# A change to a kernel

A Trainium2 kernel in raw Bass. Each change is traced through the code before it is run; then its result is given, and at the end why.

## The inputs

The reference program's inputs, by name, type and shape:

~~~text
x: float32 [16, 256, 512]
ctx_2048: float32 [16, 256, 512]
L0_attn_wq: float32 [512, 2048]
L0_attn_wk: float32 [512, 2048]
L0_attn_wv: float32 [512, 2048]
L0_attn_wo: float32 [2048, 512]
L0_xattn_gamma: float32 []
L0_ffn_router_w: float32 [512, 16]
L0_ffn_router_b: float32 [16]
L0_ffn_expert_w: float32 [512, 512]
L0_ffn_expert_b: float32 [512]
~~~

## The kernel

This version passes the check below. Parts that the changes do not touch are left out, as marked.

~~~python
import concourse.bass as bass
from concourse import mybir
from contextlib import ExitStack
import numpy as np
F32 = mybir.dt.float32
F32R = mybir.dt.float32r
BF16 = mybir.dt.bfloat16
I32 = mybir.dt.int32
ALU = mybir.AluOpType
ACT = mybir.ActivationFunctionType
AX = mybir.AxisListType
P = 128
B, L, D = 16, 256, 512
TILES = B * L // P
TB = L // P
CB = D // P
# ... lines 17 to 22 left out
XH, XD = 8, 32
XPT = P // XD
# ... lines 25 to 51 left out
def layer_norm_1(nc, x, w_all, xt, cst, wts):
# ... lines 53 to 56 left out
    with ctx:
        def sb(name, shape, dt):
            return ctx.enter_context(nc.sbuf_tensor(name, shape, dt))
        def sem(name):
            return ctx.enter_context(nc.semaphore(name))
# ... lines 62 to 83 left out
        def _(sp):
            def load_x(i):
                sp.dma_start(x_all[:, i * per:(i + 1) * per, :], xv[:, i * per:(i + 1) * per, :]).then_inc(s_x[i], 16)
# ... lines 87 to 89 left out
            load_x(0)
            load_w(0, 0)
            load_w(1, 1)
            for i in range(1, QUARTERS):
                load_x(i)
# ... lines 95 to 129 left out
        def _(dve):
            def stats(t):
                nc.vector.bn_stats(bn[:, t, :], x_all[:, t, :]).then_inc(s_bn, 1)
            def normed(n):
# ... lines 134 to 145 left out
            for i in range(QUARTERS):
# ... lines 147 to 153 left out
                normed(i * per)
                normed(i * per + 1)
                if i + 1 < QUARTERS:
                    dve.wait_ge(s_x[i + 1], 16)
                for n in range(i * per, (i + 1) * per):
                    if n + 2 < (i + 1) * per:
                        normed(n + 2)
# ... lines 161 to 191 left out
def self_attention(nc, x, w_all, rope, xt, x1, mv2, cst, wts):
    ident, identb, mask = cst["ident"], cst["identb"], cst["mask"]
    ctx = ExitStack()
    with ctx:
# ... lines 196 to 199 left out
        def sem(name):
            return ctx.enter_context(nc.semaphore(name))
# ... lines 202 to 226 left out
        s_xi, s_xo = sem("a_xi"), sem("a_xo")
# ... lines 228 to 284 left out
        def _(sp):
# ... lines 286 to 294 left out
            def load_xio(u):
                src = xv if u < PAIRS else x1
                for b in range(2):
                    sp.dma_start(xio[:, b, :, :], src[2 * (u % PAIRS) + b]).then_inc(s_xi, 16)
# ... lines 299 to 306 left out
            for s in range(0, LAST + 1):
                u, k = s // SLOTS, s % SLOTS
                for part in converted(s):
                    load_raw(*part)
# ... lines 311 to 322 left out
        def _(pool):
# ... lines 324 to 336 left out
            for s in range(FIRST, LAST + 1):
                if s - 1 in at and at[s - 1][0] in "QK":
                    turn_add(*at[s - 1])
                for part in converted(s):
                    w_rest(*part)
        @block.tensor
        def _(pe):
# ... lines 344 to 372 left out
            def out_projection(u, i):
# ... lines 374 to 378 left out
                for h in range(HG):
                    for k, (o, w) in enumerate(((ohi, whi), (ohi, wlo), (olo, whi))):
# ... lines 381 to 428 left out
        def _(act):
            def v_evac(u, i):
# ... lines 431 to 457 left out
            for s in range(0, LAST + 1):
                if s - 1 in at and at[s - 1][0] == "V":
                    v_evac(*at[s - 1][1:])
# ... lines 461 to 467 left out
                for part in converted(s):
                    w_round(*part)
        @block.vector
        def _(dve):
# ... lines 472 to 486 left out
            def residual(u, i):
                dve.wait_ge(s_xi, 32 * (u + 1))
                n = number["O", u, i]
                dve.wait_ge(s_blk, n + 1)
                row = xio[:, i // 2, i % 2, :]
                nc.vector.tensor_tensor(row, PJ[n % 3][:, :], row, ALU.add).then_inc(s_x1, 1)
                if u >= UNITS - PAIRS:
                    k = 4 * (u - (UNITS - PAIRS)) + i
                    dve.wait_ge(s_x1, 4 * u + i + 1)
                    nc.vector.bn_stats(bn[:, i, :], row).then_inc(s_bn, 1)
                    dve.wait_ge(s_bn, 2 * k + 1)
                    nc.vector.bn_aggr(mv2[:, k, :], bn[:, i, :]).then_inc(s_bn, 1)
            def maxima(a):
                dve.wait_ge(s_sc, a + 1)
                for t in range(TB):
                    lo, hi = (0, P) if t == 0 else (P, 3 * P)
                    nc.vector.tensor_reduce(nmx[:, a % 4, t:t + 1], SC[a % 2][:, lo:hi], AX.X, ALU.max,
                                            negate=True).then_inc(s_nmx, 1)
            def normalise(a):
                dve.wait_ge(s_exp, 2 * a + 2)
                nc.vector.reciprocal(rinv[:, a % 4, :], rsum[:, a % 4, :]).then_inc(s_ri, 1)
                dve.wait_ge(s_ri, a + 1)
                for t in range(TB):
                    lo, hi = (0, P) if t == 0 else (P, 3 * P)
                    nc.vector.tensor_scalar(pr[:, a % 4, lo:hi], pr[:, a % 4, lo:hi], rinv[:, a % 4, t:t + 1], None,
                                            ALU.mult).then_inc(s_pr, 1)
            def o_rest(u, h):
                dve.wait_ge(s_ohi, HG * u + h + 1)
                nc.vector.tensor_tensor(olo[:, h, :], OB[h % 2][:, :], ohi[:, h, :].bitcast(F32),
                                        ALU.subtract).then_inc(s_olo, 1)
            dve.wait_ge(s_trig, 16)
            for s in range(FIRST, LAST + 1):
                if s - 1 in at:
                    kind, u, i = at[s - 1]
                    if kind in "QK":
                        rope_mul(kind, u, i)
                    elif kind == "O":
                        residual(u, i)
                for ahead, h in REST_AT.get(s % SLOTS, ()):
                    if 0 <= s // SLOTS + ahead < UNITS:
                        o_rest(s // SLOTS + ahead, h)
                if s % 2 == 0 and 0 <= s // 2 < STEPS:
                    maxima(s // 2)
                if s % 2 and 0 <= (s - 1) // 2 < STEPS:
                    normalise((s - 1) // 2)
            dve.wait_ge(s_bn, 2 * TILES)
def cross_attention(nc, x1, ctx_in, gamma, sq, sk, mv2, mv3, x2, cst):
    ident = cst["ident"]
    ctx = ExitStack()
    with ctx:
        def sb(name, shape, dt):
            return ctx.enter_context(nc.sbuf_tensor(name, shape, dt))
        def pb(name):
            return ctx.enter_context(nc.psum_tensor(name, [P, 512], F32))
        def sem(name):
            return ctx.enter_context(nc.semaphore(name))
        PARTS = 3
        KS = PARTS * XD
        KM = KS + 2
        AHEAD = 6
        RING = 5
        STACKS = 3
        STEPS = CB * TILES
        gam = sb("gam", [P, 1], F32)
        tmp = sb("rs_tmp2", [P, 2, TILES], F32)
        rstd = sb("rstd2", [P, TILES], F32)
        shift = sb("shift2", [P, TILES], F32)
        cin = sb("cin", [P, 4, D], F32)
        xn = sb("xn2", [P, D], F32)
        qp = sb("qp", [P, 2, D], F32R)
        kp = sb("kp", [P, 2, D], F32R)
        qst = [sb(f"qst{i}", [P, XPT, D], F32R) for i in range(STACKS)]
        kst = [sb(f"kst{i}", [P, XPT, D], F32R) for i in range(STACKS)]
        vt = sb("vt", [P, 2, CB, P], F32)
        prt = [sb(f"xprt{i}", [P, XPT, D], F32) for i in range(RING)]
        nmx = sb("xnmx", [P, 2, XPT * CB], F32)
        mhi = sb("xmhi", [XPT * CB, P], F32R)
        mlo = sb("xmlo", [XPT * CB, P], F32R)
        ones = sb("xones", [P, XD], F32)
        rq = sb("xrq", [P, CB * XPT], F32)
        rrep = sb("xrrep", [P, CB, P], F32)
        osb = [sb(f"xosb{i}", [P, D], F32) for i in range(2)]
        ssb = sb("xssb", [P, D], F32)
        onm = sb("xonm", [P, D], F32)
        bn = sb("bn3", [P, 6], F32)
        SC = [pb(f"xsc{i}") for i in range(2)]
        ST = [pb(f"xst{i}") for i in range(2)]
        MX = pb("xmx")
        OB = pb("xob")
        SU = pb("xsu")
        VB = pb("xvb")
        s_shift = sem("x_shift")
        s_gam, s_var, s_sqrt, s_step = sem("x_gam"), sem("x_var"), sem("x_sqrt"), sem("x_step")
        s_xi = [sem(f"x_xi{i}") for i in range(4)]
        s_ci = [sem(f"x_ci{i}") for i in range(4)]
        s_qn, s_qhi, s_qlo = sem("x_qn"), sem("x_qhi"), sem("x_qlo")
        s_khi, s_klo = sem("x_khi"), sem("x_klo")
        s_qw, s_kw = sem("x_qw"), sem("x_kw")
        s_st = [sem(f"x_st{i}") for i in range(STACKS)]
        s_row = [sem(f"x_row{i}") for i in range(STACKS)]
        s_ones = sem("x_ones")
        s_sc, s_mx = sem("x_sc"), sem("x_mx")
        s_mt, s_mhi, s_mlo = sem("x_mt"), sem("x_mhi"), sem("x_mlo")
        s_vt, s_vte = sem("x_vt"), sem("x_vte")
        s_ts, s_exp = sem("x_ts"), sem("x_exp")
        s_pv, s_add, s_su = sem("x_pv"), sem("x_add"), sem("x_su")
        s_oe, s_se = sem("x_oe"), sem("x_se")
        s_sq, s_ri, s_rr, s_rt = sem("x_sq"), sem("x_ri"), sem("x_rr"), sem("x_rt")
        s_on, s_x2, s_bn = sem("x_on"), sem("x_x2"), sem("x_bn")
        block = ctx.enter_context(nc.Block())
        cv = ctx_in.rearrange("b (t p) d -> (b t) p d", p=P)
        x1v = x1.rearrange("b p t d -> b t p d")
        FIRST, LAST = -4 * CB, CB * (TILES + 2) + 3
        def tile(n):
            return 0 <= n < TILES
# ... lines 602 to 616 stand in the diff
                sp.wait_ge(s_qw, 16 * m + 16)
                sp.wait_ge(s_kw, 16 * m + 16)
                if m >= STACKS:
                    sp.wait_ge(s_ts, 16 * (m - STACKS) + 16)
                qv = sq[m % 2].rearrange("h (j r) d -> h r j d", j=XPT)
                kv = sk[m % 2].rearrange("h (j r) d -> h r j d", j=XPT)
                for c in range(PARTS):
# ... lines 624 to 651 stand in the diff
            def pair_sum(n, k):
                s = CB * n + 2 * k
                a, b = prt[s % RING], prt[(s + 1) % RING]
                pool.wait_ge(s_pv, s + 1)
                for h in range(XPT):
                    pool.wait_ge(s_exp, 4 * (s + 1) + h + 1)
                    nc.gpsimd.tensor_tensor(a[:, h, :], a[:, h, :], b[:, h, :], ALU.add).then_inc(s_add, 1)
            def residual(n):
                pool.wait_ge(s_on, n + 1)
                nc.gpsimd.tensor_tensor(x2[:, n, :], onm[:, :], x2[:, n, :], ALU.add).then_inc(s_x2, 1)
            for i in range(STACKS):
# ... lines 663 to 677 stand in the diff
                m, h = g // CB, g % CB
                if h == 0 and q == 0:
                    pe.wait_ge(s_st[m % STACKS], 16 * 2 * PARTS * (m // STACKS + 1))
                if 4 * g + q >= 2:
                    pe.wait_ge(s_mx, 4 * g + q - 1)
                nc.tensor.matmul(SC[q % 2][:, :], qst[m % STACKS][0:KS, h, q * P:(q + 1) * P],
                                 kst[m % STACKS][0:KS, h, :], start=True, stop=True).then_inc(s_sc, 1)
            def transposed_scores(s, h):
                n, c = s // CB, s % CB
                if c == 0 and h == 0:
                    pe.wait_ge(s_row[n % STACKS], 32 * (n // STACKS + 1))
                if 4 * s + h >= 2:
                    pe.wait_ge(s_exp, 4 * s + h - 1)
                nc.tensor.matmul(ST[h % 2][:, :], kst[n % STACKS][0:KM, h, c * P:(c + 1) * P],
                                 qst[n % STACKS][0:KM, h, :], start=True, stop=True).then_inc(s_ts, 1)
            def weigh(s):
                n, c = s // CB, s % CB
                pe.wait_ge(s_exp, 4 * s + 4)
                pe.wait_ge(s_vte, n + 1)
                if c == 0:
                    pe.wait_ge(s_oe, n)
                for h in range(XPT):
                    rows = slice(XD * h, XD * (h + 1))
                    last = nc.tensor.matmul(OB[rows, :], vt[:, n % 2, c, rows], prt[s % RING][:, h, :],
                                            start=(c == 0), stop=(c == CB - 1))
                last.then_inc(s_pv, 1)
            def sums(n, k):
                pe.wait_ge(s_add, XPT * (2 * n + k + 1))
                if k == 0:
                    pe.wait_ge(s_se, n)
                for h in range(XPT):
                    rows = slice(XD * h, XD * (h + 1))
                    last = nc.tensor.matmul(SU[rows, :], ones[:, :], prt[(CB * n + 2 * k) % RING][:, h, :],
                                            start=(k == 0), stop=(k == 1))
                last.then_inc(s_su, 1)
            def values(n):
                pe.wait_ge(s_ci[n % 4], 16 * (n // 4 + 1))
                if n >= 2:
                    pe.wait_ge(s_ri, n - 1)
                for c in range(CB):
                    last = nc.tensor.transpose(VB[:, c * P:(c + 1) * P], cin[:, n % 4, c * P:(c + 1) * P], ident[:, :])
                last.then_inc(s_vt, 1)
            def max_transposes(n):
                pe.wait_ge(s_mx, 16 * n + 16)
                pe.wait_ge(s_mlo, n)
                nc.tensor.transpose(MX[0:XPT * CB, 0:P], nmx[:, n % 2, :], ident[:, :]).then_inc(s_mt, 1)
            def sums_by_query(n):
                pe.wait_ge(s_se, n + 1)
                pe.wait_ge(s_vte, min(n + 2, TILES))
                pe.wait_ge(s_on, n)
                for q in range(CB):
                    last = nc.tensor.matmul(VB[:, q * XPT:(q + 1) * XPT], ssb[:, q * P:(q + 1) * P], ident[:, 0:P:XD],
                                            start=True, stop=True)
                last.then_inc(s_sq, 1)
            def inverses(n):
                pe.wait_ge(s_rr, n + 1)
                pe.wait_ge(s_vte, min(n + 3, TILES))
                for q in range(CB):
                    last = nc.tensor.transpose(VB[:, q * P:(q + 1) * P], rrep[:, q, :], ident[:, :])
                last.then_inc(s_rt, 1)
            def middle(n, c):
                if c == 0:
                    if tile(n - 1):
                        sums(n - 1, 0)
                    if tile(n):
                        values(n)
                if c == 1 and tile(n - 2):
                    inverses(n - 2)
                if c == 2:
                    if tile(n - 1):
                        sums(n - 1, 1)
                    if tile(n + 1):
                        max_transposes(n + 1)
                if c == 3 and tile(n - 1):
                    sums_by_query(n - 1)
            pe.wait_ge(s_ones, STACKS + 1)
            for s in range(FIRST, LAST):
                for i in range(XPT):
                    if 0 <= s + AHEAD < STEPS:
                        scores(s + AHEAD, i)
                    if 0 <= s < STEPS:
                        transposed_scores(s, i)
                    if i == 1:
                        middle(s // CB, s % CB)
                if 0 <= s - 1 < STEPS:
                    weigh(s - 1)
        @block.scalar
        def _(act):
            rstd_of_all(nc, act, None, rstd, tmp, s_var, s_sqrt, s_step, scale=XSCALE)
            act.wait_ge(s_gam, 16)
            act.wait_ge(s_shift, 1)
            def normed(m):
                act.wait_ge(s_xi[m % 4], 16 * (m // 4 + 1))
                act.wait_ge(s_qlo, m)
                nc.scalar.activation(xn[:, :], x2[:, m, :], ACT.Identity, scale=rstd[:, m:m + 1],
                                     bias=shift[:, m:m + 1]).then_inc(s_qn, 1)
            def q_round(m):
                act.wait_ge(s_qn, m + 1)
                act.wait_ge(s_qw, 16 * m)
                nc.scalar.activation(qp[:, 0, :], xn[:, :], ACT.Copy).then_inc(s_qhi, 1)
            def k_round(m):
                act.wait_ge(s_ci[m % 4], 16 * (m // 4 + 1))
                act.wait_ge(s_kw, 16 * m)
                nc.scalar.activation(kp[:, 0, :], cin[:, m % 4, :], ACT.Copy).then_inc(s_khi, 1)
            def exps(s, h):
                act.wait_ge(s_ts, 4 * s + h + 1)
                if h == 0 and s >= RING:
                    old = s - RING
                    act.wait_ge(s_pv, old + 1)
                    if old % 2 == 0:
                        act.wait_ge(s_su, old // 2 + 1)
                    else:
                        act.wait_ge(s_add, XPT * (old // 2 + 1))
                nc.scalar.activation(prt[s % RING][:, h, :], ST[h % 2][:, :], ACT.Exp).then_inc(s_exp, 1)
            def v_evac(n):
                act.wait_ge(s_vt, n + 1)
                if n >= 2:
                    act.wait_ge(s_pv, CB * (n - 1))
                nc.scalar.activation(vt[:, n % 2, :, :].rearrange("p c n -> p (c n)"), VB[:, :],
                                     ACT.Copy).then_inc(s_vte, 1)
            def output_evac(n):
                act.wait_ge(s_pv, CB * n + CB)
                if n >= 2:
                    act.wait_ge(s_on, n - 1)
                nc.scalar.activation(osb[n % 2][:, :], OB[:, :], ACT.Copy).then_inc(s_oe, 1)
            def sums_evac(n):
                act.wait_ge(s_su, 2 * n + 2)
                act.wait_ge(s_sq, n)
                nc.scalar.activation(ssb[:, :], SU[:, :], ACT.Copy).then_inc(s_se, 1)
            def max_round(n):
                act.wait_ge(s_mt, n + 1)
                if n >= 1:
                    act.wait_ge(s_row[(n - 1) % STACKS], 32 * ((n - 1) // STACKS + 1))
                nc.scalar.activation(mhi[:, :], MX[0:XPT * CB, 0:P], ACT.Copy).then_inc(s_mhi, 1)
            def repeat(n):
                act.wait_ge(s_ri, n + 1)
                act.wait_ge(s_rt, n)
# ... lines 815 to 822 stand in the diff
                    if 0 <= s < STEPS:
                        exps(s, h)
                    for do, d in WORK.get((c, h), ()):
                        if tile(n + d):
                            do(n + d)
        @block.vector
        def _(dve):
            nc.vector.tensor_scalar(tmp[:, 0, :], mv2[:, :, 1], EPS, None, ALU.add).then_inc(s_var, 1)
            dve.wait_ge(s_var, 1)
            rstd_of_all(nc, None, dve, rstd[:, :], tmp, s_var, s_sqrt, s_step, scale=XSCALE)
            nc.vector.scalar_tensor_tensor(shift[:, :], mv2[:, :, 0], -1.0, rstd[:, :], ALU.mult, ALU.mult).then_inc(s_shift, 1)
            def maximum(g, q):
                m, h = g // CB, g % CB
                dve.wait_ge(s_sc, 4 * g + q + 1)
                if h == 0 and q == 0 and m >= 2:
                    dve.wait_ge(s_mt, m - 1)
                k = CB * h + q
                nc.vector.tensor_reduce(nmx[:, m % 2, k:k + 1], SC[q % 2][:, :], AX.X, ALU.max,
                                        negate=True).then_inc(s_mx, 1)
            def max_rest(n):
                dve.wait_ge(s_mhi, n + 1)
                nc.vector.tensor_tensor(mlo[:, :], MX[0:XPT * CB, 0:P], mhi[:, :].bitcast(F32),
                                        ALU.subtract).then_inc(s_mlo, 1)
            def one_over_sums(n):
                dve.wait_ge(s_sq, n + 1)
                dve.wait_ge(s_rr, n)
                nc.vector.reciprocal(rq[:, :], VB[:, 0:CB * XPT]).then_inc(s_ri, 1)
            def output(n):
                dve.wait_ge(s_rt, n + 1)
                dve.wait_ge(s_x2, n)
                nc.vector.tensor_tensor(onm[:, :], osb[n % 2][:, :], VB[:, :], ALU.mult).then_inc(s_on, 1)
            def statistics(n):
                dve.wait_ge(s_x2, n + 1)
                dve.wait_ge(s_bn, 2 * n)
                nc.vector.bn_stats(bn[:, :], x2[:, n, :]).then_inc(s_bn, 1)
            def mean_and_variance(n):
                dve.wait_ge(s_bn, 2 * n + 1)
                nc.vector.bn_aggr(mv3[:, n, :], bn[:, :]).then_inc(s_bn, 1)
            WORK = {(0, 1): ((statistics, -3),), (0, 2): ((mean_and_variance, -3),), (2, 0): ((output, -2),),
                    (2, 2): ((max_rest, 1),), (3, 3): ((one_over_sums, -1),)}
            for s in range(FIRST, LAST):
                n, c = s // CB, s % CB
                for q in range(XPT):
                    if 0 <= s + AHEAD < STEPS:
                        maximum(s + AHEAD, q)
                    for do, d in WORK.get((c, q), ()):
                        if tile(n + d):
                            do(n + d)
            dve.wait_ge(s_bn, 2 * TILES)
def expert_mix(nc, router_w, router_b, expert_w, expert_b, mv3, x2, out, cst):
    ident, tri, ones = cst["ident"], cst["tri"], cst["ones"]
    ctx = ExitStack()
    with ctx:
        def sb(name, shape, dt):
            return ctx.enter_context(nc.sbuf_tensor(name, shape, dt))
        def pb(name):
            return ctx.enter_context(nc.psum_tensor(name, [P, 512], F32))
        def sem(name):
            return ctx.enter_context(nc.semaphore(name))
        TE = TILES * E
        BITS = 30
        PER = TE // 4
        z = sb("z", [P, TILES, D], F32)
        ew = sb("ew", [P, CB, D], F32)
        ewp = [sb(f"ewp{i}", [P, CB, D], F32R) for i in range(2)]
        rw = sb("rw", [P, CB, E], F32)
        rwp = [sb(f"rwp{i}", [P, CB, E], F32R) for i in range(2)]
        eb = sb("eb", [P, D], F32)
        rb = sb("rb", [P, E], F32)
        tmp = sb("rs_tmp3", [P, 2, TILES], F32)
        rstd = sb("rstd3", [P, TILES], F32)
        xn = sb("xn3", [P, 2, D], F32)
        xp = [sb(f"xp{i}", [P, 2, CB * P], F32R) for i in range(2)]
        prob = sb("prob", [P, TILES, E], F32)
        rmax = sb("rmax", [P, TILES], F32)
        rinv = sb("rinv3", [P, TILES], F32)
        bits = sb("bits", [P, 2, E], I32)
        thr = sb("thr", [P, E], I32)
        add = sb("add", [P, E], I32)
        cand = sb("cand", [P, E], I32)
# ... lines 903 to 1005 left out
        def _(act):
# ... lines 1007 to 1010 left out
            def split(n, t, more2):
                act.wait_ge(s_tr, n + 1)
                if not (isinstance(n, int) and n < 2):
                    act.wait_ge(s_lg, n - 1)
                nc.scalar.activation(xp[t][:, 0, :], TR[t][:, :], ACT.Copy).then_inc(s_hi, 1)
                act.wait_ge(s_lo, n + 1)
                nc.scalar.activation(z[:, at(n), :].rearrange("p o d -> p (o d)"), TR[t][:, :],
                                     ACT.Copy).then_inc(s_keep, 1)
            lookahead(act, lambda t: None, split)
# ... lines 1020 to 1052 left out
        def _(dve):
# ... lines 1054 to 1062 left out
            def normed(n, t):
                if not (isinstance(n, int) and n < 2):
                    dve.wait_ge(s_tr, n - 1)
                nc.vector.tensor_scalar(xn[:, t, :], x2[:, at(n), :].rearrange("p o d -> p (o d)"), mv3[:, at(n), 0],
                                        rstd[:, at(n)], ALU.subtract, ALU.mult).then_inc(s_xn, 1)
            def rest(n, t, more2):
                if more2:
                    normed(n + 2, t)
# ... lines 1071 to 1073 left out
            lookahead(dve, lambda t: normed(t, t), rest)
# ... lines 1075 to 1144 left out
            with dve.Fori(0, TILES) as n:
                nc.vector.scalar_tensor_tensor(col(z, n), col(z, n), coef[:, bass.ds(n, 1)], col(x2, n), ALU.mult,
                                               ALU.add).then_inc(s_out, 1)
def decoder_layer(nc, x, ctx_in, w_all, gamma, router_w, router_b, expert_w, expert_b, rope, out):
    xt = nc.dram_tensor("xt_scratch", [B, P, 2, CB, L], F32).ap()
    x1 = nc.dram_tensor("x1_scratch", [B, P, TB, D], F32).ap()
# ... lines 1151 to 1153 left out
    with ctx:
# ... lines 1155 to 1163 left out
            def sem(name):
                return weights.enter_context(nc.semaphore(name))
# ... lines 1166 to 1170 left out
        x2 = sb("x2", [P, TILES, D], F32)
        cross_attention(nc, x1, ctx_in, gamma, sq, sk, mv2, mv3, x2, cst)
        expert_mix(nc, router_w, router_b, expert_w, expert_b, mv3, x2, out, cst)
# ... lines 1174 to 1203 left out
~~~

## The check

Each version is built for the chip and then run in the instruction-level simulator with its race detector on. The run must end, and the outputs must be finite and agree with the reference within bounds. A version can fail by a data race, a semaphore race, a deadlock, NaN or inf, wrong values, a read of memory that it has not written, or a refusal by the build. The simulator fills memory that was never written with NaN and refuses most reads of bytes that still belong to an earlier tile.

## Change 1, to the kernel above

~~~diff
--- before.py
+++ after.py
@@ -602,15 +602,17 @@
         @block.sync
         def _(sp):
             sp.dma_start(gam[:, :], gamma.rearrange("(a b) -> a b", a=1).broadcast_to([P, 1])).then_inc(s_gam, 16)
-            def load(m):
+            def load_x(m):
+                sp.dma_start(x2[:, m, :], x1v[m // 2, m % 2]).then_inc(s_xi[m % 4], 16)
+            def load_context(m):
                 if m >= 4:
                     sp.wait_ge(s_vt, m - 3)
                     sp.wait_ge(s_klo, m - 3)
-                sp.dma_start(x2[:, m, :], x1v[m // 2, m % 2]).then_inc(s_xi[m % 4], 16)
                 sp.dma_start(cin[:, m % 4, :], cv[m]).then_inc(s_ci[m % 4], 16)
-            def write_parts(m):
+            def write_queries(m):
                 sp.wait_ge(s_qlo, m + 1)
                 sp.dma_start(sq[m % 2].rearrange("h p d -> p h d"), qp[:, :, :].bitcast(F32)).then_inc(s_qw, 16)
+            def write_keys(m):
                 sp.wait_ge(s_klo, m + 1)
                 sp.dma_start(sk[m % 2].rearrange("h p d -> p h d"), kp[:, :, :].bitcast(F32)).then_inc(s_kw, 16)
             def read_stacks(m):
@@ -624,28 +626,28 @@
                     rows = slice(XD * c, XD * (c + 1))
                     sp.dma_start(qst[m % STACKS][rows, :, :].bitcast(F32), qv[c // 2]).then_inc(s_st[m % STACKS], 16)
                     sp.dma_start(kst[m % STACKS][rows, :, :].bitcast(F32), kv[c % 2]).then_inc(s_st[m % STACKS], 16)
-            def max_rows(m):
-                for k, (part, here) in enumerate(((mhi, s_mhi), (mlo, s_mlo))):
-                    sp.wait_ge(here, m + 1)
-                    row = qst[m % STACKS][KS + k:KS + k + 1, :, :].rearrange("o h (q n) -> o (h q) n", n=P)
-                    sp.dma_start(row.bitcast(F32), part[:, :].bitcast(F32)).then_inc(s_row[m % STACKS], 16)
             for m in range(4):
-                load(m)
+                load_x(m)
+                load_context(m)
+            load_x(4)
             for n in range(-3, TILES):
                 if tile(n + 2):
                     read_stacks(n + 2)
-                if tile(n + 1):
-                    max_rows(n + 1)
                 if tile(n + 3):
-                    write_parts(n + 3)
+                    write_queries(n + 3)
+                    write_keys(n + 3)
                 if n >= 0 and tile(n + 4):
-                    load(n + 4)
+                    load_context(n + 4)
+                if n >= 0 and tile(n + 5):
+                    sp.wait_ge(s_qn, n + 2)
+                    load_x(n + 5)
         @block.gpsimd
         def _(pool):
-            def split(m):
+            def q_rest(m):
                 pool.wait_ge(s_qhi, m + 1)
                 nc.gpsimd.tensor_tensor(qp[:, 1, :], xn[:, :], qp[:, 0, :].bitcast(F32),
                                         ALU.subtract).then_inc(s_qlo, 1)
+            def k_rest(m):
                 pool.wait_ge(s_khi, m + 1)
                 nc.gpsimd.tensor_tensor(kp[:, 1, :], cin[:, m % 4, :], kp[:, 0, :].bitcast(F32),
                                         ALU.subtract).then_inc(s_klo, 1)
@@ -663,15 +665,17 @@
                 nc.gpsimd.memset(kst[i][KS:KM, :, :].bitcast(F32), 1.0).then_inc(s_ones, 1)
                 pool.wait_ge(s_ones, i + 1)
             nc.gpsimd.memset(ones[:, :], 1.0).then_inc(s_ones, 1)
-            for n in range(-3, TILES + 2):
+            for n in range(-4, TILES + 2):
                 if tile(n - 1):
                     pair_sum(n - 1, 1)
                 if tile(n + 3):
-                    split(n + 3)
+                    k_rest(n + 3)
                 if tile(n):
                     pair_sum(n, 0)
                 if tile(n - 2):
                     residual(n - 2)
+                if tile(n + 4):
+                    q_rest(n + 4)
         @block.tensor
         def _(pe):
             def scores(g, q):
@@ -815,8 +819,13 @@
                 nc.scalar.activation(rrep[:, :, :].rearrange("p q (h r) -> p (q h) r", r=XD),
                                      rq[:, :].unsqueeze(2).broadcast_to([P, CB * XPT, XD]), ACT.Copy,
                                      scale=gam[:, 0:1]).then_inc(s_rr, 1)
-            WORK = {(0, 1): ((repeat, -2),), (0, 2): ((v_evac, 0),), (0, 3): ((normed, 3),), (1, 0): ((output_evac, -1),), (1, 1): ((q_round, 3),),
-                    (1, 2): ((k_round, 3),), (2, 2): ((max_round, 1),), (2, 3): ((sums_evac, -1),)}
+            def max_rows(m):
+                for k, (part, here) in enumerate(((mhi, s_mhi), (mlo, s_mlo))):
+                    act.wait_ge(here, m + 1)
+                    row = qst[m % STACKS][KS + k:KS + k + 1, :, :].rearrange("o h (q n) -> o (h q) n", n=P)
+                    act.dma_start(row.bitcast(F32), part[:, :].bitcast(F32)).then_inc(s_row[m % STACKS], 16)
+            WORK = {(0, 0): ((k_round, 3),), (0, 1): ((repeat, -2),), (0, 2): ((v_evac, 0),), (1, 0): ((output_evac, -1),),
+                    (1, 1): ((normed, 4),), (1, 3): ((q_round, 4),), (2, 2): ((max_round, 1),), (2, 3): ((sums_evac, -1),), (3, 0): ((max_rows, 1),)}
             for s in range(FIRST, LAST):
                 n, c = s // CB, s % CB
                 for h in range(XPT):
~~~

### Trace

1. Inventory, in the diff's order.
- SP hunk 1: `load` becomes `load_x` (x2, `s_xi[m % 4]`) and `load_context` (cin, `s_ci`). `write_parts` becomes `write_queries` (sq, `s_qw`) and `write_keys` (sk, `s_kw`).
- SP hunk 2: `max_rows` leaves SP. `load_x(4)` is issued in the prologue, and later `load_x(n + 5)` follows a wait on `s_qn`.
- Pool: `split` becomes `q_rest` (xn, qp, `s_qlo`) and `k_rest` (cin, kp, `s_klo`). The loop starts at -4 and q runs one tile earlier.
- ACT: `max_rows` now writes qst rows 96 and 97 from mhi/mlo, with `s_row`. WORK moves k_round to (0,0)+3, normed to (1,1)+4, q_round to (1,3)+4 and max_rows to (3,0)+1.

2. Reach of the loops. CB = 4 and FIRST = -16, so ACT starts at n = -4. There normed(4 + n) is normed(0), and Pool's first trip is n = -4 with q_rest(0). With TILES = 32, the last normed(31) falls at n = 27, inside LAST. `tile()` guards every index, so no tile is lost.

3. The loads of x2. SP issues load_x(0), load_context(0), and so on to load_x(3), load_context(3), then `load_x(4)`. For m < 4 load_context has no wait, and `load_x` has none at all. Hence load_x(0) and load_x(4) are both in flight, and both increment `s_xi[0]` by 16.

4. Who consumes that? normed(0) has `act.wait_ge(s_xi[m % 4], 16 * (m // 4 + 1))`, which is `s_xi[0] >= 16`. Could something order load_x(4) after this wait? In the old code load(4) sat behind `s_vt >= 1` and `s_klo >= 1`. Pool's split(0) increments `s_klo` only after waiting `s_qhi >= 1`, which follows normed(0). In the new prologue nothing stands between the two DMAs. The Trainium skill's DMA page says that completions on one issuing engine are not FIFO, and that two DMAs in flight sharing one semaphore can fill each other's count. So 16 can be reached partly by load_x(4) while x2[:, 0, :] is incomplete. This wait can be met by different increments.

5. Is the steady state the same? At n = 0, `sp.wait_ge(s_qn, n + 2)` requires `s_qn >= 2`, so normed(1) is finished before load_x(5) uses `s_xi[1]`. At n = 10, `s_qn >= 12` covers normed(11) before load_x(15) on `s_xi[3]`. At n = 26, `s_qn >= 28` covers normed(27) before load_x(31). Only load_x(4) lacks its counterpart, `s_qn >= 1`.

6. Context ring. load_context(4) waits for `s_vt >= 1` and `s_klo >= 1`, so values(0) and k_rest(0) have finished with cin slot 0. k_rest(0) itself follows k_round(0) through `s_khi`. This closes for the data and for `s_ci[0]`.

7. xn and qp. normed(m) waits `s_qlo >= m`, so q_rest(m-1) has read xn. q_round(m) waits `s_qw >= 16m`, so the write of tile m-1 has left qp. The k path has the same pair in `s_kw` and `s_klo`. Operands are SBUF float32 forms already used, and Pool touches no PSUM.

8. Waits removed from SP with max_rows. Old trip n = -1 ran read_stacks(1), max_rows(0), write_parts(2). max_rows(0) waited for `s_mhi >= 1`, hence tile 0's maxima, hence scores(0), hence PE's wait on `s_st[0]`. That proved the reads of sq[0] and sk[0] complete before write 2 reused slot 0. What replaces it?

9. New n = -1: read_stacks(1) waits `s_qw >= 32` and `s_kw >= 32`; `if m >= STACKS` is false. write_queries(2) waits `s_qlo >= 3`. q_round(2) sits at ACT n = -2, c = 3's predecessor slot (1,3), with s = -7, and PE reaches scores(0) only at s = -6. No link to a wait on `s_st[0]` appears. The DMA writing sq[0] therefore has no such wait between it and read_stacks(0)'s reads of it. This may be a second fault, a DRAM data race.

10. Does it persist for later tiles? write_queries(3) has no link to a wait on `s_st[1]` either. For m = 4, read_stacks(3) waits `s_ts >= 16`, so transposed_scores(3,3) is done. PE issued scores groups up to 9 before it, which include tile 2 and its `s_st[2]` wait. From m = 4 on the slot reuse is ordered.

11. max_rows on ACT. Is qst free? At m = n + 1 ACT has already waited `s_ts >= 16n + 13` in exps(4n+3, 0), past tile m-3. mhi is protected by max_round's wait on `s_row >= 32 * ...`, and mlo by `s_mhi` after it. max_rest needs max_round(m) only, already issued at (2,2), so ACT's wait on `s_mlo` can be met. An ACT-issued DMA without a cast is legal.

12. Cycle check. normed(4) at n = 0 needs load_x(4), issued in the prologue. load_x(5) needs normed(1), done at n = -3. q_round(m) at n = m-4 needs write_queries(m-1), whose SP predecessor read_stacks(m-2) wants `s_ts` of tile m-5 only. load_context(m-1) wants values(m-5) and k_rest(m-5), both in the past. No cycle shows.

13. Weighing. Two points remain: `s_xi[0]` carries two DMAs in flight against normed(0)'s wait for 16, and sq/sk slots are rewritten at tiles 2 and 3 without a wait on `s_st` that shows the reads ended. The first sits at ACT's first tile and is met before write_queries(2). The forecast is a semaphore race on `s_xi[0]`, with the DRAM data race as the alternative.

Verdict before the run: it fails with a semaphore race (chance of passing: 8 in 100).

### Result

The version failed with a semaphore race.

~~~text
SemaphoreRace: SP (I-20323) increments semaphore 150:x_xi0 from 16 to 32 and is not ordered after Activation (I-25624)'s wait for it >= 16, which can be met by SP (I-20315) (incremented it to 16) and also by this update: on hardware the wait may pass after either.
~~~

## Trying a fix

Step 4 found it: x_xi0 is `s_xi[0]`, Activation I-25624 is normed(0), SP I-20315 is load_x(0), I-20323 is load_x(4). Step 5 names the missing `s_qn >= 1`. Steps 8 to 10 add a doubt about the sq/sk reads; a wait on `s_st` gives that order directly.

~~~diff
--- before.py
+++ after.py
@@ -611,4 +611,6 @@
                 sp.dma_start(cin[:, m % 4, :], cv[m]).then_inc(s_ci[m % 4], 16)
             def write_queries(m):
+                if m >= 2:
+                    sp.wait_ge(s_st[(m - 2) % STACKS], 16 * 2 * PARTS * ((m - 2) // STACKS + 1))
                 sp.wait_ge(s_qlo, m + 1)
                 sp.dma_start(sq[m % 2].rearrange("h p d -> p h d"), qp[:, :, :].bitcast(F32)).then_inc(s_qw, 16)
@@ -630,5 +632,4 @@
                 load_x(m)
                 load_context(m)
-            load_x(4)
             for n in range(-3, TILES):
                 if tile(n + 2):
@@ -639,5 +640,5 @@
                 if n >= 0 and tile(n + 4):
                     load_context(n + 4)
-                if n >= 0 and tile(n + 5):
+                if n >= -1 and tile(n + 5):
                     sp.wait_ge(s_qn, n + 2)
                     load_x(n + 5)
~~~

At n = -1 load_x(4) follows `s_qn >= 1`, so its increment comes after normed(0)'s wait. Before write m, the `s_st` wait asks for 96 per use, exactly what has been issued through read_stacks(m-2), and covers write_keys too. Those DMAs need no later SP step, and normed(4) runs only at n = 0, so no cycle appears. The remaining risk is an order lost in moving max_rows to ACT. Chance of passing: 88 in 100.

The patched version passed the check.

The pass confirms that the race on `s_xi[0]` is gone; the patched version was not run on a chip. The patch cures the fault but gives up issuing load_x(4) in the prologue. By the code, `sp.wait_ge(s_qn, 1)` before it there would also order it; that form was not run. The need of the `s_st` hunk is not proven; by the code it adds an explicit wait for those reads at tiles 2 and 3 and is redundant from tile 4 on.

## Why change 1 failed

The message names an increment that is not ordered after a wait which it could meet. Such an increment is safe when it is ordered after that wait, or after the increments that the wait counts; load_x(4) was ordered after neither. Before the change, load(4) stood behind `s_klo >= 1`, hence after normed(0). The Trainium skill's DMA page has the chip side: two DMAs in flight on one semaphore can fill each other's count, so normed(0) could read an incomplete x2 tile. A chip could be harmed too (not run).

The trace in hindsight. The forecast was right. Steps 3 and 4 decided it, and step 5's recount of the later loads holds.

Step 12, "wants `s_ts` of tile m-5 only": `read_stacks(m-2)` also waits for `s_qw` and `s_kw` at 16(m-1). Those writes belong to earlier trips, so there is still no cycle.

Step 9, "c = 3's predecessor slot (1,3)": the slot is c = 1, h = 3. Its s = -7 is right.

Step 13, "sq/sk slots are rewritten at tiles 2 and 3": `write_keys(3)` is ordered, since `k_round(3)` follows `exps(0, 0)`, and PE had issued `scores(6, 0)` after its `s_st[1]` wait. Only sq and sk at tile 2 and sq at tile 3 lack a link to a wait on `s_st`.

No run reported a fault there. The patched version supplies these links with its `s_st` wait, so its pass does not show whether the checker would have objected without them.

To carry over. When a change issues a DMA load earlier in a ring of semaphores, check that the new issue is ordered after the consumer's wait on the previous load with the same index, or after that previous load's own increments, starting with the prologue. Data going to different tiles does not make a shared semaphore safe.
